# A change to a kernel

A Trainium2 kernel in raw Bass. Each change is traced through the code before it is run; then its result is given, and at the end why.

## The inputs

The reference program's inputs, by name, type and shape:

~~~text
x: float32 [32, 64, 256]
ctx_1024: float32 [32, 1601, 256]
L0_xattn_Wq: float32 [256, 256]
L0_xattn_Wk: float32 [256, 256]
L0_xattn_Wv: float32 [256, 256]
L0_attn_Wq: float32 [256, 64]
L0_attn_Wk: float32 [256, 64]
L0_attn_Wv: float32 [256, 256]
L0_ffn_w1: float32 [1024, 256]
L0_ffn_conv_w: float32 [1024, 1, 3]
L0_ffn_conv_b: float32 [1024]
L0_ffn_w2: float32 [256, 1024]
L1_xattn_W_kv: float32 [256, 512]
L1_xattn_W_q: float32 [256, 256]
L1_xattn_W_proj: float32 [256, 256]
L1_xattn_b_proj: float32 [256]
L1_attn_Wq: float32 [16, 16, 16]
L1_attn_Wk: float32 [16, 16, 16]
L1_attn_Wv: float32 [16, 16, 16]
L1_attn_W_O: float32 [256, 256]
L1_ffn_router_w: float32 [8, 256]
L1_ffn_gate_w: float32 [8, 1024, 256]
L1_ffn_up_w: float32 [8, 1024, 256]
L1_ffn_down_w: float32 [8, 256, 1024]
~~~

## The kernel

This version passes the check below. Parts that the changes do not touch are left out, as marked.

~~~python
from contextlib import ExitStack
import concourse.bass as bass
from concourse import mybir
ALU = mybir.AluOpType
ACT = mybir.ActivationFunctionType
F32 = mybir.dt.float32
F32R = mybir.dt.float32r
I32 = mybir.dt.int32
BF16 = mybir.dt.bfloat16
AX = mybir.AxisListType.X
P = 128
B, S, D = 32, 64, 256
NK = 1601
NKP = NK + 1
TILES = B * S // P
KT = D // P
KEY_TILES = -(-NK // P)
LAST_KEYS = NK - (KEY_TILES - 1) * P
HEADS, HD = 16, 16
PAIRS = HEADS // 2
HPT = P // HD
HID = 1024
HT = HID // P
EXPERTS = 8
CHUNK = 256
CHUNKS = B * S // CHUNK
# ... lines 27 to 30 left out
FFN_STEPS = 4 * CHUNKS + 15
# ... lines 32 to 35 left out
SLOT_TILE = 256
SUBS = SLOT_TILE // P
# ... lines 38 to 40 left out
REGIONS = EXPERTS + 1
# ... lines 42 to 44 left out
VW = HD + 1
# ... lines 46 to 48 left out
KEY_CHUNKS = [(c, min(512, NK - c)) for c in range(0, NK, 512)]
HALF = NKP // 2 + NKP // 2 % 2
MAX_CHUNKS = [(0, 512), (512, HALF - 512), (HALF, 512), (HALF + 512, NKP - HALF - 512)]
PROJ_CHUNKS = [(0, HALF - 400), (HALF - 400, 400), (HALF, 400), (HALF + 400, NKP - HALF - 400)]
CTX_PARTS = 2
MAX_UNITS = 2 * PAIRS
K_PIECES = [("k", o, c) for o in range(KT) for c in range(len(PROJ_CHUNKS))]
V_PIECES = [("v", t, min(t + 2, KEY_TILES)) for t in range(0, KEY_TILES, 2)]
# ... lines 57 to 63 stand in the diff
EXP_P4_AT = (8, 10, 11, PLACES)
COPY_P4T_AT = (9, 11, 12, PLACES + 3)
P4T_AT = (8, 10, 12, PLACES + 2)
O4_AT = (9, 11, 13, PLACES + 3)
O4T_AT = (11, 13, PLACES + 3, PLACES + 5)
WO_AT = PLACES + 6
ROUTE_AT = (PLACES + 9, PLACES + 10)
RANKS_AT = 7
QUERY_AT = (PLACES + 6, PLACES + 7)
QUARTERS = 4
HPQ = HEADS // QUARTERS
# ... lines 75 to 78 left out
def chunk_at(step, at):
    f, late = divmod(step - at, 4)
    return [f] if late == 0 and 0 <= f < CHUNKS else []
def keys_of(t):
    return P if t < KEY_TILES - 1 else LAST_KEYS
class Tally:
# ... lines 85 to 87 left out
    def up(self, n=1):
        self.done += n
        return self.now()
    def now(self, less=0):
        fixed = self.base + self.done - less
        return fixed if self.trip is None else self.trip * self.rate + fixed
# ... lines 94 to 99 left out
def build(nc, io, out):
    ctx = ExitStack()
    with ctx:
# ... lines 103 to 114 left out
        pad_rows = sb("pad_rows", [P, SUBS, ROW])
# ... lines 116 to 129 left out
        head_of = sb("head_of", [P, HPT])
        causal = sb("causal", [P, P])
        cat = sb("cat", [P, D])
        shift = sb("shift", [P, HEADS * S // 2], BF16)
        m8 = sb("m8", [P, 4, 32])
        wo = sb("wo", [P, 4, D])
        w_cp4 = sb("w_cp4", [P, 4, D])
        spread = sb("spread", [P, 4, 32])
        def scope():
            held = ExitStack()
            return held, lambda name, shape, dt=F32: held.enter_context(nc.sbuf_tensor(name, shape, dt))
# ... lines 141 to 144 left out
        xg = [sb_m(f"xg{n}", [P, SUBS, ROW]) for n in range(TOKEN_BUFS)]
# ... lines 146 to 151 left out
        scaled = [sb_m(f"scaled{n}", [P, SUBS, D]) for n in range(2)]
        past = sb_m("past", [P, REGIONS, SLOT_TILES])
# ... lines 154 to 167 left out
        vals = sb_b("vals", [P, 2, KEY_TILES * HEADS * VW + HD])
        k_hi = sb_b("k_hi", [P, 2, KT, NKP], F32R)
        k_lo = sb_b("k_lo", [P, 2, KT, NKP], F32R)
        probs = sb_b("probs", [P, PROBS, HEADS * S])
        qbd_hi = sb_b("qbd_hi", [P, 2, KT, HPT * S], F32R)
        qbd_lo = sb_b("qbd_lo", [P, 2, KT, HPT * S], F32R)
        q_hi = sb_b("q_hi", [P, KT, P], F32R)
        q_lo = sb_b("q_lo", [P, KT, P])
        wkv_hi = sb_b("wkv_hi", [P, KT, 2 * D], F32R)
        wkv_lo = sb_b("wkv_lo", [P, KT, 2 * D], F32R)
# ... lines 178 to 186 left out
        k_hi_at = vals_at + 8 * (KEY_TILES * HEADS * VW + HD)
        k_lo_at = k_hi_at + 4 * row_b
        probs_at = k_lo_at + 4 * row_b
        qbd_hi_at = probs_at + 4 * PROBS * HEADS * S
        qbd_lo_at = qbd_hi_at + 8 * KT * HPT * S
        side_at = qbd_lo_at + 8 * KT * HPT * S + 8 * KT * P + 16 * KT * D
        filled = [0]
        def put(name, shape, dt=F32, at=None):
            if at is not None and whole(at) > filled[0]:
                sb(f"gap_{name}", [P, (whole(at) - filled[0]) // 4])
                filled[0] = whole(at)
            size = 2 if dt is BF16 else 4
# ... lines 199 to 203 left out
        ctxN = put("ctxN", [P, 2, KEY_TILES, D])
# ... lines 205 to 208 left out
        probsAT = put("probsAT", [P, KEY_TILES, P], at=k_lo_at)
# ... lines 210 to 217 left out
        hidden_f.append(put("hidden_f2", [P, HT, CHUNK], at=probs_at + 8 * HEADS * S))
        vout = put("vout", [P, KT, D])
        xf = [put(f"xf{n}", [P, D], at=None if n else qbd_hi_at + 4 * KT * HPT * S) for n in range(TPC)]
# ... lines 221 to 224 left out
        w2q = put("w2q", [P, HT, D], BF16, at=qbd_lo_at + 4 * KT * HPT * S)
# ... lines 226 to 231 left out
        mv_s = put("mv_s", [P, 2])
        rstd_s = put("rstd_s", [P, 2])
# ... lines 234 to 237 left out
        slots_d = nc.dram_tensor("slots_d", (REGIONS * REGION, ROW), F32).ap()
# ... lines 239 to 266 left out
        wkv_raw = probs[:, 0, :]
        def vals_of(n, t):
            all_of = vals[:, n, 0:KEY_TILES * HEADS * VW].rearrange("p (t h d) -> p t h d", h=HEADS, d=VW)
            return all_of[:, t, :, :]
        tile_head = small[:, 88:92]
        def head_in(q, k):
            return HPT * (q // 2) + 4 * (k // 2) + 2 * (q % 2) + k % 2
        def cat_of(q):
            half = cat[:, q // 2 * HPT * HD:(q // 2 + 1) * HPT * HD]
            return half.rearrange("p (r q h e) -> p r q h e", r=2, q=2, e=HD)[:, :, q % 2, :, :]
# ... lines 277 to 288 left out
        S_ = {n: sem(n) for n in """
            first_in weights_in consts_ready ctxT_in ctxN_in ctxB_in wkv_in out_stored
# ... lines 291 to 296 left out
            wkv_hi_ready wkv_lo_ready ctx_hi_ready ctx_lo_ready proj_ps k_raw_ready k_hi_ready k_lo_ready v_ready mx_ps mx_red m8_ready m8T_ps shift_ready
            qB_ps qB_ready q_hi_ready q_lo_ready qbd_hi_ready qbd_lo_ready sc_ps pr_ready pv_done sums_ready den_ps cp_zero cp_in ones_ready attn_ready
            po_ps sqkv_ps sqkv_ready skbd_ready s4_ps s4_masked s4_centred p4_ready p4T_ps p4T_ready o4_ps weighed4_ready o4T_ps cat_ready wo_ps
            logits_ps gates_ready rexp_in rexp_out rsum_ready rsum_ps places_ready acc_ready
            ids_ready mask_ready ranks_ps slots_ready experts_ready pads_in x_spread sum_in tile0_in tile1_in tile2_in raw0_in raw1_in raw2_in
# ... lines 302 to 311 left out
        first_loads = [
            (wqT_raw, io["w_xqT"]), (wkT_raw, io["w_xkT"]), (wv_raw, io["w_xv"]),
            (x[:, :, :], io["x"]), (w1_raw, io["w1T"]), (w2_raw, io["w2T"])]
        loads = [(w[n][:, :, :], io["w_" + n]) for n in WEIGHTS] + [
            (wo[:, :, :], io["w_o"]), (convw[:, :, :], io["conv_w"]), (convb[:, :], io["conv_b"])]
# ... lines 317 to 322 left out
        def _(sp):
            for dst, src in first_loads:
                sp.dma_start(dst, src).then_inc(s.first_in, 16)
            def pair_of(src, i):
                return src[bass.ds(2 * i, 2), :, :].rearrange("b p n -> p b n")
            sp.dma_start(ctxT[:, :, :], pair_of(io["ctxT"], 0)).then_inc(s.ctxT_in, 16)
            for dst, src in loads:
                sp.dma_start(dst, src).then_inc(s.weights_in, 16)
# ... lines 331 to 336 stand in the diff
                sp.wait_ge(s.av_ps, i)
                sp.dma_start(nkeys, pair_of(io["ctxN"], i)).then_inc(s.ctxN_in, 16)
            def load_ctx(n, a):
                sp.wait_ge(s.ctx_lo_ready, (KT * n + a) * CTX_PARTS)
                sp.dma_start(ctx_raw[:, :], io["ctxT"][n, :, a * NKP:(a + 1) * NKP]).then_inc(s.ctxB_in, 16)
            slots_by_sub = slots_d.rearrange("(r i s p) c -> s r p i c", r=REGIONS, s=SUBS, p=P)
            def pad_regions(regions):
                for r in regions:
                    for k in range(SUBS):
                        sp.dma_start(slots_by_sub[k, r], pad_rows[:, k, None, :].broadcast_to([P, REGION // SLOT_TILE, ROW])).then_inc(s.pads_in, 16)
            sp.wait_ge(s.scores_ps, TILES)
            sp.dma_start(ctx_raw[:, :], io["ctxT"][0, :, 0:NKP]).then_inc(s.ctxB_in, 16)
# ... lines 349 to 369 stand in the diff
                      .then_inc(s.ctxB_in, 16)
            def load_tile(i):
                if i >= TOKEN_BUFS:
                    sp.wait_ge(s.xgT_ps, i - TOKEN_BUFS + 1)
                    sp.wait_ge(s.added, 16 * SUBS * (i - TOKEN_BUFS + 1))
                row = sp.value_load(row_u[0:1, i:i + 1], min_val=0, max_val=REGIONS * REGION - SLOT_TILE)
                sp.dma_start(xg[i % TOKEN_BUFS][:, :, :], slots_d[bass.ds(row, SLOT_TILE), :].rearrange("(s p) c -> p s c", p=P))\
                  .then_inc((s.tile0_in, s.tile1_in, s.tile2_in)[i % TOKEN_BUFS], 16)
            def load_unit(u, first):
# ... lines 379 to 381 left out
                sp.dma_start(unit_raw[u % RAWS][:, :], io["experts"][bass.ds(first + u % 2, 1), :, :].rearrange("e p n -> (e p) n"))\
                  .then_inc((s.raw0_in, s.raw1_in, s.raw2_in)[u % RAWS], 16)
            sp.wait_ge(s.proj_ps, B * len(PIECES))
            sp.wait_ge(s.ctx_lo_ready, B * KT * CTX_PARTS)
            sp.wait_ge(s.ctx_hi_ready, B * KT * CTX_PARTS)
            for u in range(2):
                sp.dma_start(unit_raw[u][:, :], io["experts"][u]).then_inc((s.raw0_in, s.raw1_in)[u], 16)
# ... lines 389 to 404 left out
            sp.wait_ge(s.added, 16 * SUBS * SLOT_TILES)
# ... lines 406 to 408 left out
        def _(g):
# ... lines 410 to 425 left out
            g.affine_select(out=head_of[:, :], in_=head_of[:, :], compare_op=ALU.is_ge, fill=0.0, base=0,
                            pattern=[[-HD, HPT]], channel_multiplier=1).then_inc(s.consts_ready, 1)
# ... lines 428 to 430 left out
            g.affine_select(out=head_of[:, :], in_=head_of[:, :], compare_op=ALU.is_ge, fill=0.0, base=HD - 1,
                            pattern=[[HD, HPT]], channel_multiplier=-1).then_inc(s.consts_ready, 1)
# ... lines 433 to 436 left out
            g.memset(w_cp4[:, :, :], 0.0).then_inc(s.cp_zero, 1)
            g.memset(spread[:, :, :], 0.0).then_inc(s.cp_zero, 1)
            g.wait_ge(s.cp_zero, 2)
            for j in range(4):
                g.affine_select(out=spread[:, j, :], in_=spread[:, j, :], compare_op=ALU.not_equal, fill=1.0, base=-(32 * j + HD),
                                pattern=[[0, 32]], channel_multiplier=1).then_inc(s.cp_zero, 1)
# ... lines 443 to 447 left out
            g.iota(pad_rows[:, :, D:ROW].bitcast(I32), pattern=[[P, SUBS], [0, ROW - D]], base=B * S, channel_multiplier=1)\
# ... lines 449 to 452 left out
            def rsqrt(mv=mv, rstd=rstd):
                g.wait_ge(s.ln_var, var.up())
                g.tensor_tensor(rstd[:, 0:1], mv[:, 1:2], eps[:, :], ALU.add).then_inc(s.pool_step, 1)
                g.wait_ge(s.pool_step, step.up())
                g.tensor_tensor(rstd[:, 1:2], rstd[:, 0:1], neghalf[:, :], ALU.pow).then_inc(s.ln_rstd, 1)
            def enter(phase, i, first=0):
                for t in (step, var):
                    t.enter(phase, i, first)
            def leave(phase, n, first=0):
                for t in (step, var):
                    t.leave(phase, n, first)
            def ffn(at):
                for _ in chunk_at(at, 3) + chunk_at(at, 5):
# ... lines 466 to 476 stand in the diff
            scp = Tally(B=2 * KEY_TILES)
            ctp = Tally(B=2 * KT * CTX_PARTS)
            kp = Tally(B=2 * len(K_PIECES))
            xnp = Tally(B=3)
            slots = Tally(B=1)
            xnp.up(TILES + 1)
            bt = (qb, sqk, s4p, scp, ctp, kp, xnp, slots)
            def split_keys(n):
                for p, (_, a, chunk) in enumerate(K_PIECES):
                    c, width = PROJ_CHUNKS[chunk]
                    g.wait_ge(s.k_hi_ready, kp.up())
                    g.tensor_tensor(k_lo[:, n, a, c:c + width], k_raw[p % 2][:, 0:width], k_hi[:, n, a, c:c + width].bitcast(F32),
                                    ALU.subtract).then_inc(s.k_lo_ready, 1)
            def split_ctx(part):
                a, half = divmod(part, CTX_PARTS)
                cols = slice(half * (NKP // CTX_PARTS), (half + 1) * (NKP // CTX_PARTS))
                g.wait_ge(s.ctx_hi_ready, ctp.up())
                g.tensor_tensor(ctx_lo[:, a, cols], ctx_raw[:, cols], ctx_hi[:, a, cols].bitcast(F32), ALU.subtract).then_inc(s.ctx_lo_ready, 1)
            def spread_queries(b):
                for to, part, done in ((qbd_hi, q_hi[:, :, :].bitcast(F32), s.qbd_hi_ready), (qbd_lo, q_lo[:, :, :], s.qbd_lo_ready)):
                    g.tensor_tensor(to[:, b, :, :].rearrange("p a (h q) -> p a h q", h=HPT),
                                    part[:, :, None, b * S:b * S + S].broadcast_to([P, KT, HPT, S]),
                                    head_of[:, None, :, None].broadcast_to([P, KT, HPT, S]), ALU.mult).then_inc(done, 1)
            def split_queries():
                g.wait_ge(s.q_hi_ready, qb.up())
                g.tensor_tensor(q_lo[:, :, :].rearrange("p k t -> p (k t)"), qT.rearrange("p k t -> p (k t)"),
                                q_hi[:, :, :].bitcast(F32).rearrange("p k t -> p (k t)"), ALU.subtract).then_inc(s.q_lo_ready, 1)
# ... lines 504 to 516 left out
            def pool_pair(first, last, ranked):
# ... lines 518 to 521 left out
                if not first:
                    rsqrt()
# ... lines 524 to 538 left out
                if not last:
                    split_ctx(0)
                    split_ctx(1)
                    rsqrt()
                    xnp.up()
                    split_ctx(2)
                    split_ctx(3)
                if not first:
                    rsqrt()
                    xnp.up()
                if not last:
                    split_queries()
                    g.wait_ge(s.sc_ps, scp.now() + KEY_TILES)
                    spread_queries(0)
# ... lines 553 to 575 stand in the diff
                    t.enter("B", i, 2)
                pool_pair(False, False, True)
            leave("B", TILES - 3, 2)
            for t in bt:
                t.leave("B", TILES - 3, 2)
            pool_pair(False, True, True)
            rsqrt()
            g.wait_ge(s.sqkv_ready, sqk.up(3))
# ... lines 584 to 586 left out
            rsqrt()
            scatter()
            def add_tile(i):
                g.wait_ge(s.eo_ready, (i + 1) * SUBS)
                if i == 0:
                    g.wait_ge(s.sum_in, 16)
                else:
                    g.wait_ge(s.added, 16 * SUBS * i)
                for k in range(SUBS):
# ... lines 596 to 600 left out
        def _(act):
            names = dict(xn_ps=dict(A=1, B=3), rexp=dict(B=1), xs_ps=dict(A=1), qk_ps=dict(A=1), nmax=dict(A=1), attT=dict(A=1), qkv=dict(A=1),
                         snmax=dict(A=1), spT=dict(A=1),
                         xqT=dict(F=TPC), rows=dict(F=2), conv=dict(F=HT),
                         proj=dict(B=2 * len(PIECES)), sc=dict(B=2 * KEY_TILES), pv=dict(B=2),
# ... lines 606 to 614 left out
            def copy_xnT(at=0):
                act.wait_ge(s.xn_ps, T["xn_ps"].up())
                act.copy(xnT[:, :, :].rearrange("p k t -> p (k t)"), bank(at, 256)).then_inc(s.xnT_ready, 1)
            act.wait_ge(s.consts_ready, NCONST)
            act.wait_ge(s.fold_ps, 1)
            act.copy(fold[:, :, :].rearrange("p k n -> p (k n)"), bank(0)).then_inc(s.fold_ready, 1)
            act.wait_ge(s.fold_ps, 2)
            act.copy(vout[:, :, :].rearrange("p k n -> p (k n)"), bank(1)).then_inc(s.fold_ready, 1)
            def copy_qkT():
                act.wait_ge(s.qk_ps, T["qk_ps"].up())
                act.copy(qkT[:, :, :].rearrange("p k t -> p (k t)"), bank(0, 256, at=256)).then_inc(s.qk_ready, 1)
            def copy_xsT():
                act.wait_ge(s.xs_ps, T["xs_ps"].up())
                act.copy(xsT[:, :, :].rearrange("p k t -> p (k t)"), bank(0, 256)).then_inc(s.xsT_ready, 1)
            def copy_qkv():
                act.wait_ge(s.qkv_ps, T["qkv"].up())
                act.copy(qk_s, bank(0, 256, slice(0, 64), 256)).then_inc(s.qkv_ready, 1)
                act.copy(v_s, bank(2, 256)).then_inc(s.qkv_ready, 1)
# ... lines 633 to 636 left out
            def copy_pT_s():
                act.wait_ge(s.spT_ps, T["spT"].up())
                act.copy(pT_s, bank(2, P, at=384)).then_inc(s.spT_ready, 1)
            def centre_taps(q):
                f, m = divmod(q, GROUPS)
# ... lines 642 to 646 left out
            def ffn(step):
                for m in range(GROUPS):
                    for f in chunk_at(step, 9 + m):
                        centre_taps(GROUPS * f + m)
                for f in chunk_at(step, 8):
                    act.wait_ge(s.xf_ps, f + 1)
                    act.copy(xsT_hi[:, :, :].rearrange("p k t -> p (k t)"), bank(3)).then_inc(s.xf_hi_ready, 1)
                for f in chunk_at(step, 17):
                    act.wait_ge(s.rows_ps, f + 1)
                    act.copy(rowscale[:, :], bank(3, CHUNK)).then_inc(s.rows_ready, 1)
                for f in chunk_at(step, 13):
                    act.wait_ge(s.taps_done, HT * (f + 1))
                    mine = hidden_f[f % HID_BUFS][:, :, :].rearrange("p j t -> p (j t)")
                    act.activation(mine, mine, ACT.Silu).then_inc(s.silu_done, 1)
                    if step < 2 * TILES:
                        act.activation(reload[:, :], eps[:, :], ACT.Exp)
            def act_pair_a(i):
# ... lines 664 to 672 left out
                act.copy(probsAT[:, 4:8, :].rearrange("p t q -> p (t q)"), bank(6)).then_inc(s.pTa_ready, 1)
                act.wait_ge(s.pT_ps, 4 * i + 4)
                act.copy(probsAT[0:LAST_KEYS, 12, :], bank(0, P, slice(0, LAST_KEYS))).then_inc(s.pTa_ready, 1)
                ffn(2 * i)
# ... lines 677 to 685 left out
                act.copy(attT[:, :, :].rearrange("p k t -> p (k t)"), bank(5, 256)).then_inc(s.attT_ready, 1)
                ffn(2 * i + 1)
# ... lines 688 to 691 left out
            def evac(piece, n):
                act.wait_ge(s.proj_ps, T["proj"].up())
                at = 6 - pieces_evac[0] % 2
                pieces_evac[0] += 1
                kind, a, b = piece
                if kind == "k":
                    c, width = PROJ_CHUNKS[b]
                    p = pieces_evac[0] - 1
                    if p >= 2:
                        act.wait_ge(s.k_lo_ready, T["k_lo"].now() + p - 1)
                    act.copy(k_raw[p % 2][:, 0:width], bank(at, width)).then_inc(s.k_raw_ready, 1)
                    act.copy(k_hi[:, n, a, c:c + width], bank(at, width)).then_inc(s.k_hi_ready, 1)
                elif b - a == 2:
                    act.copy(vals_of(n, slice(a, b))[:, :, :, 0:HD], bank(at).rearrange("p (t h d) -> p t h d", h=HEADS, d=HD)).then_inc(s.v_ready, 1)
                else:
                    act.copy(vals_of(n, a)[0:LAST_KEYS, :, 0:HD], bank(at, D, slice(0, LAST_KEYS)).rearrange("p (h d) -> p h d", d=HD)).then_inc(s.v_ready, 1)
            def round_ctx(part):
                a, half = divmod(part, CTX_PARTS)
                cols = slice(half * (NKP // CTX_PARTS), (half + 1) * (NKP // CTX_PARTS))
                if half == 0:
                    act.wait_ge(s.ctxB_in, T["ctx"].up(16))
                act.copy(ctx_hi[:, a, cols], ctx_raw[:, cols]).then_inc(s.ctx_hi_ready, 1)
            pieces_evac = [0]
            def exp_p4(q):
                act.wait_ge(s.s4_centred, T["s4"].up())
                act.activation(s4[q % 2], s4[q % 2], ACT.Exp, scale=HD ** -0.5).then_inc(s.p4_ready, 1)
            def copy_p4T():
                act.wait_ge(s.p4T_ps, T["p4T"].up())
                act.copy(p4T.rearrange("p h t -> p (h t)"), bank(7)).then_inc(s.p4T_ready, 1)
            def finish(tile):
                if tile == 3:
                    copy_xnT(7)
                if tile == 5:
                    act.wait_ge(s.sqkv_ps, T["sqkv"].up())
                    act.copy(sqT.rearrange("p k t -> p (k t)"), bank(7, 256)).then_inc(s.sqkv_ready, 1)
                    act.copy(skT.rearrange("p k t -> p (k t)"), bank(7, 256, at=256)).then_inc(s.sqkv_ready, 1)
                    act.copy(v4[:, 0:D], bank(6, 256)).then_inc(s.sqkv_ready, 1)
# ... lines 729 to 743 left out
            def query():
                act.wait_ge(s.qB_ps, T["qB"].up())
                act.mul(qT.rearrange("p k t -> p (k t)"), bank(7, 256), HD ** -0.5).then_inc(s.qB_ready, 1)
                act.wait_ge(s.qB_ready, T["qmul"].up())
                act.copy(q_hi[:, :, :].rearrange("p k t -> p (k t)"), qT.rearrange("p k t -> p (k t)")).then_inc(s.q_hi_ready, 1)
            def copy_sums():
                act.wait_ge(s.pv_done, T["pv"].up())
                act.copy(sums_sb[:, :], bank(4, D)).then_inc(s.sums_ready, 1)
            def act_pair(first, last):
                for b in range(2):
                    if last and b == 1:
                        copy_sums()
                    if not (last and b == 1):
# ... lines 757 to 759 left out
                        for piece in PIECES:
                            evac(piece, (b + 1) % 2)
                        T["k_lo"].up(len(K_PIECES))
                    for t in range(KEY_TILES):
# ... lines 764 to 768 left out
                                       ACT.Exp).then_inc(s.pr_ready, 1)
                        if not first:
                            finish(b * PLACES + t)
                        if not last:
                            if t % 2:
                                for part in CTX_AT[b].get(t - 1, ()):
                                    round_ctx(part)
                            prepare(b * PLACES + t)
# ... lines 777 to 802 stand in the diff
            act_pair(True, False)
            with act.Fori(1, TILES - 1) as i:
                enter("B", i, 1)
                act_pair(False, False)
            leave("B", TILES - 2, 1)
            act_pair(False, True)
            copy_sums()
            def round_wide(u):
# ... lines 811 to 813 left out
                act.copy(unit_hi[u % 2][:, 0:UP_GATE], unit_raw[u % RAWS][:, 0:UP_GATE]).then_inc(s.wide_hi, 1)
            def round_down(u):
                if u >= 2:
                    act.wait_ge(s.down_ps, u - 1)
                act.copy(unit_hi[u % 2][:, UP_GATE:UW], unit_raw[u % RAWS][:, UP_GATE:UW]).then_inc(s.down_hi, 1)
            def round_x(i):
# ... lines 820 to 822 left out
                act.copy(xT_hi[i % 2][:, :, :].rearrange("p k t -> p (k t)"), bank(6)).then_inc(s.xg_hi_ready, 1)
# ... lines 824 to 828 left out
            def round_hidden(m):
                u, pair = divmod(m, 2)
# ... lines 831 to 833 left out
                act.copy(h_hi[u % 2][:, 2 * pair:2 * pair + 2, :], hidden[m % 2][:, :, :]).then_inc(s.h_hi_ready, 1)
            round_wide(0)
            for tile in range(PLACES + KEY_TILES):
# ... lines 837 to 853 left out
        def _(pe):
            names = dict(xn=dict(A=1), xnT=dict(A=1), places=dict(), qB_sb=dict(), mask=dict(), xs=dict(A=1), xsT=dict(A=1), qk=dict(A=1), probsA=dict(A=1), pT=dict(A=4),
# ... lines 856 to 858 left out
                         qbd=dict(B=2), pr=dict(B=2 * KEY_TILES),
                         attn=dict(B=2), sums=dict(B=2), sqkv=dict(B=3), skbd=dict(B=QUARTERS), s4_masked=dict(B=QUARTERS), p4=dict(B=QUARTERS), p4T=dict(B=QUARTERS),
                         weighed4=dict(B=QUARTERS), cat=dict(B=QUARTERS), x_done=dict(A=2, F=TPC, B=3),
                         ctx=dict(A=16), ctxB=dict(B=2 * KT * CTX_PARTS))
# ... lines 863 to 916 left out
            def hidden_group(q):
                f, m = divmod(q, GROUPS)
# ... lines 919 to 930 left out
            def ffn(step):
                for m in range(GROUPS):
                    for f in chunk_at(step, 9 + m):
                        hidden_group(GROUPS * f + m)
                for f in chunk_at(step, 8):
                    pe.wait_ge(s.xf_ready, TPC * (f + 1))
                    if f >= 2:
                        pe.wait_ge(s.diag_ready, TPC * (f - 1))
                    for a in range(KT):
                        for k in range(TPC):
                            mm = pe.transpose(bank(3, P, at=a * CHUNK + k * P), xf[k][:, a * P:a * P + P], ident[:, :])
                    mm.then_inc(s.xf_ps, 1)
                for f in chunk_at(step, 15):
                    pe.wait_ge(s.hmax_ready, TPC * (f + 1))
                    if f:
                        pe.wait_ge(s.x_done, added(f - 1))
                    for k in range(TPC):
                        mm = pe.transpose(bank(3, P, at=k * P), hmax[:, k * P:k * P + P], ident[:, :])
                    mm.then_inc(s.hmaxT_ps, 1)
                for f in chunk_at(step, 17):
                    pe.wait_ge(s.diag_ready, TPC * (f + 1))
                    for k in range(TPC):
                        mm = pe.matmul(bank(3, P, at=k * P), ones[:, :], diag[:, k, :], start=True, stop=True)
                    mm.then_inc(s.rows_ps, 1)
                for f in chunk_at(step, 18):
                    pe.wait_ge(s.hq_ready, f + 1)
                    for k in range(TPC):
                        for j in range(HT):
                            mm = pe.matmul(bank(3, D, at=k * D), hq[:, j, k * P:k * P + P], w2q[:, j, :], start=j == 0, stop=j == HT - 1)
                    mm.then_inc(s.o_ps, 1)
                    T["x_done"].up(TPC)
            def pe_pair_a(i):
# ... lines 963 to 976 left out
                ffn(2 * i)
                pe.wait_ge(s.probsA_ready, T["probsA"].up())
                for t in range(KEY_TILES):
                    to = (5, 6, 7, 0)[t // 4]
                    if t == KEY_TILES - 1 and not first:
                        pe.wait_ge(s.qkv_ready, T["qkv"].up(2))
                    mm = pe.transpose(bank(to, P, slice(0, keys_of(t)), (t % 4) * P), probsA[:, t * P:t * P + keys_of(t)], ident[:, :])
                    if t % 4 == 3 or t == KEY_TILES - 1:
# ... lines 985 to 988 left out
                for t in range(KEY_TILES):
# ... lines 990 to 994 left out
                    for b in range(2):
                        mm = pe.matmul(bank(4, D, slice(b * S, b * S + S)), probsAT[rows, t, b * S:b * S + S], ctxN[rows, b, t, :],
                                       start=t == 0, stop=t == KEY_TILES - 1)
# ... lines 998 to 1010 left out
                ffn(2 * i + 1)
# ... lines 1012 to 1026 left out
            ffn(2 * TILES)
# ... lines 1028 to 1031 left out
            ffn(2 * TILES + 1)
            ffn(2 * TILES + 2)
            count = [0]
            def project(piece, n):
                kind, a, b = piece
                at = 6 - count[0] % 2
                count[0] += 1
                p = count[0] - 1
                if p >= 2 and p - 2 < len(K_PIECES):
                    pe.wait_ge(s.k_hi_ready, T["k_sb"].now() + p - 1)
                elif p >= 2:
                    pe.wait_ge(s.v_ready, T["v_sb"].now() + p - 1 - len(K_PIECES))
                if kind == "k":
                    c, width = PROJ_CHUNKS[b]
                    cols = slice(a * P, a * P + P)
                    for k in range(KT):
                        pe.matmul(bank(at, width), wkv_hi[:, k, cols], ctx_hi[:, k, c:c + width], start=k == 0, stop=False)
                        pe.matmul(bank(at, width), wkv_hi[:, k, cols], ctx_lo[:, k, c:c + width], start=False, stop=False)
                        mm = pe.matmul(bank(at, width), wkv_lo[:, k, cols], ctx_hi[:, k, c:c + width], start=False, stop=k == KT - 1)
                else:
                    for t in range(a, b):
                        rows = slice(0, keys_of(t))
                        keys = slice(t * P, t * P + keys_of(t))
                        to = bank(at, D, rows, (t - a) * D)
                        for k in range(KT):
                            pe.matmul(to, ctx_hi[:, k, keys], wkv_hi[:, k, D:2 * D], start=k == 0, stop=False)
                            pe.matmul(to, ctx_hi[:, k, keys], wkv_lo[:, k, D:2 * D], start=False, stop=False)
                            mm = pe.matmul(to, ctx_lo[:, k, keys], wkv_hi[:, k, D:2 * D], start=False, stop=k == KT - 1)
                mm.then_inc(s.proj_ps, 1)
            def maxima(n, u):
                pair, half = divmod(u, 2)
# ... lines 1063 to 1070 left out
            def weigh(n, t):
                rows = slice(0, keys_of(t))
                pe.wait_ge(s.pr_ready, T["pr"].up())
                for g in range(4):
                    for j in range(4):
                        h = 4 * g + j
                        mine = (t * HEADS + h) * VW
                        mm = pe.matmul(bank(4, S, slice(32 * j, 32 * j + 32), g * S), vals[rows, n, mine:mine + 32],
                                       probs[rows, t % PROBS, at_head(h):at_head(h) + S],
                                       start=t == 0 and g == 0, stop=t == KEY_TILES - 1, skip_group_check=True)
                if t == KEY_TILES - 1:
# ... lines 1082 to 1089 left out
            def finish(place, ranked, queries):
# ... lines 1091 to 1104 left out
                if place == 0:
                    pe.wait_ge(s.attn_ready, T["attn"].up(2))
                    pe.wait_ge(s.cp_in, 16 * (HEADS + 1))
                    for k in range(4):
                        mm = pe.matmul(bank(7, D), attn4[:, k, :], w_cp4[:, k, :], start=k == 0, stop=k == 3)
# ... lines 1110 to 1145 left out
                if place in O4_AT:
# ... lines 1147 to 1153 left out
                    for k in range(HPQ):
                        mine = head_in(q, k) * HD
                        mm = pe.matmul(bank(5, P, slice(32 * k, 32 * k + 32)), v4[:, mine:mine + 2 * HD], p4T[:, k, :],
# ... lines 1157 to 1184 left out
            def pe_batch(n, first, last, ranked):
                ahead = not (last and n == 1)
                pieces = list(PIECES) if ahead else []
# ... lines 1188 to 1193 left out
                if ahead:
                    pe.wait_ge(s.ctx_lo_ready, T["ctxB"].up(KT * CTX_PARTS))
                for u in range(MAX_UNITS):
                    maxima(n, u)
                    if not (first and n == 0):
                        if u == 0:
                            weigh(1 - n, KEY_TILES - 1)
                        if u == 2:
                            end_batch(1 - n)
                    if ahead and u in PIECE_AFTER:
                        project(pieces.pop(0), 1 - n)
                T["mx"].up(MAX_UNITS)
                if ahead:
                    project(pieces.pop(0), 1 - n)
# ... lines 1208 to 1210 left out
                for piece in pieces:
                    project(piece, 1 - n)
# ... lines 1213 to 1217 left out
                def scores(t):
# ... lines 1219 to 1225 left out
                    for a in range(KT):
                        for keys_part, queries in ((k_hi, qbd_hi), (k_hi, qbd_lo), (k_lo, qbd_hi)):
                            for r, part in halves:
                                mm = pe.matmul(bank(2 * (t % 2) + r, 256, rows, a * 256), keys_part[part, n, a, keys],
                                               queries[part, n, a, r * 256:r * 256 + 256], start=False, stop=keys_part is k_lo, skip_group_check=True)
                    mm.then_inc(s.sc_ps, 1)
                def beside(place):
# ... lines 1233 to 1236 left out
                for t in range(0, KEY_TILES, 2):
                    for one in range(t, min(t + 2, KEY_TILES)):
                        scores(one)
                    beside(n * PLACES + t)
                    if t:
                        weigh(n, t - 2)
                        weigh(n, t - 1)
                    beside(n * PLACES + t + 1)
            def pe_pair(first, last, ranked):
                for n in range(2):
                    pe_batch(n, first, last, ranked)
            prepare(QUERY_AT[0])
# ... lines 1249 to 1261 stand in the diff
            for i in range(1, TILES - 1):
                pe_pair(False, False, i >= 2)
            pe_pair(False, True, True)
            weigh(1, KEY_TILES - 1)
            end_batch(1)
            for place in range(ROUTE_AT[1] + 1):
                finish(place, True, False)
# ... lines 1269 to 1275 left out
            def transpose_tile(i):
# ... lines 1277 to 1279 left out
                for k in range(KT):
                    for n in range(SUBS):
# ... lines 1282 to 1303 left out
            def down(u):
                _, _, out_hi = unit_parts(unit_hi[u % 2])
                _, _, out_lo = unit_parts(unit_lo[u % 2])
                i, half = divmod(u, 2)
                pe.wait_ge(s.h_lo_ready, 2 * (u + 1))
                pe.wait_ge(s.down_lo, u + 1)
                for n in range(SUBS):
                    if not half and i:
                        pe.wait_ge(s.eo_ready, (i - 1) * SUBS + n + 1)
# ... lines 1313 to 1327 left out
        def _(v):
# ... lines 1329 to 1351 left out
            def normalize(xi, xn=xn[:, :], mv=mv, rstd=rstd):
                v.wait_ge(s.ln_rstd, T["rstd"].up())
                return v.tensor_scalar(xn, xi, mv[:, 0:1], rstd[:, 1:2], ALU.subtract, ALU.mult)
# ... lines 1355 to 1367 left out
            for n, (r, q) in enumerate(((w1_raw, w1q), (w2_raw, w2q))):
                v.tensor_scalar(r, r, small[:, 82 + n:83 + n], MAGIC, ALU.mult, ALU.add).then_inc(s.vec_step, 1)
                v.wait_ge(s.vec_step, own())
                v.tensor_scalar(r, r, MAGIC, 1.0, ALU.subtract, ALU.min).then_inc(s.vec_step, 1)
# ... lines 1372 to 1374 left out
            def norm_s(xi):
                v.wait_ge(s.x_done, T["x_done"].now())
                v.tensor_copy(carrier_v[:, :], eps[:, :])
                moments(xi, stat_s, mv_s)
                normalize(xi, xs[:, :], mv_s, rstd_s).then_inc(s.xs_ready, 1)
# ... lines 1380 to 1402 left out
            def quantise_x(t):
                f, k = divmod(t, TPC)
# ... lines 1405 to 1408 left out
                stepped(v.tensor_scalar(xf[k][:, :], x[:, t, :], mv_f[:, 0:1], rstd_f[:, 1:2], ALU.subtract, ALU.mult))
# ... lines 1410 to 1417 left out
                v.tensor_scalar(xf[k][:, :], xf[k][:, :], MAGIC, x_step[:, one], ALU.subtract, ALU.mult).then_inc(s.xf_ready, 1)
            def rest_of_xf(f):
                v.wait_ge(s.xf_hi_ready, f + 1)
                v.tensor_tensor(xsT_lo[:, :, :].rearrange("p k t -> p (k t)"), bank(3),
                                xsT_hi[:, :, :].bitcast(F32).rearrange("p k t -> p (k t)"), ALU.subtract).then_inc(s.xf_lo_ready, 1)
            def side_taps(q):
                f, m = divmod(q, GROUPS)
# ... lines 1425 to 1451 left out
            def scale_hidden(f):
# ... lines 1453 to 1455 left out
                v.tensor_scalar(hq[:, :, :], mine, MAGIC, MAGIC, ALU.add, ALU.subtract).then_inc(s.hq_ready, 1)
# ... lines 1457 to 1462 left out
            def ffn(step):
                for f in chunk_at(step, 8):
                    rest_of_xf(f)
                for m in range(GROUPS):
                    for f in chunk_at(step, 9 + m):
                        side_taps(GROUPS * f + m)
                for f in chunk_at(step, 17):
                    scale_hidden(f)
                for f in chunk_at(step, 18):
                    add_ffn(f)
                for f in chunk_at(step, 15):
                    hidden_steps(f)
                for k in range(TPC):
                    for f in chunk_at(step, 3 + 2 * k):
                        moments_f(TPC * f + k)
                    for f in chunk_at(step, 13 + k):
                        hidden_max(f, k)
                for k in range(TPC):
                    for f in chunk_at(step, 4 + 2 * k):
                        quantise_x(TPC * f + k)
            def vec_pair_a(i):
                first, xi = i == 0, x[:, i, :]
                if not first:
                    norm_s(x[:, i - 1, :])
                    ffn(2 * i - 1)
# ... lines 1488 to 1498 left out
                ffn(2 * i)
# ... lines 1500 to 1505 left out
                    add_s(x[:, i - 1, :])
                v.wait_ge(s.outA_ps, T["outA"].up())
                v.tensor_tensor(xi, bank(7, D), xi, ALU.add).then_inc(s.x_done, 1)
                T["x_done"].up()
            vec_pair_a(0)
            v.wait_ge(s.weights_in, WEIGHTS_IN)
            for i in range(1, TILES):
# ... lines 1513 to 1518 stand in the diff
            ffn(2 * TILES + 1)
# ... lines 1520 to 1528 stand in the diff
            def tile_of_x(i):
                return x[:, bass.ds(i, 1), :].rearrange("p a n -> p (a n)")
            def end_batch(b):
                v.wait_ge(s.den_ps, T["den"].up())
                mine = attn4[:, :, b * S:b * S + S]
                v.reciprocal(mine, bank(7, D).rearrange("p (g q) -> p g q", g=4)).then_inc(s.vec_step, 1)
                v.wait_ge(s.vec_step, own())
                v.tensor_tensor(mine, sums_sb[:, :].rearrange("p (g q) -> p g q", g=4), mine, ALU.mult).then_inc(s.attn_ready, 1)
            def maxima(b, first):
                for u in range(MAX_UNITS):
                    pair, half = divmod(u, 2)
# ... lines 1540 to 1550 left out
                v.scalar_tensor_tensor(sh8[:, 1, :], bank(2, P), -1.0, sh8[:, 0, :], ALU.mult, ALU.subtract)\
# ... lines 1552 to 1567 left out
            def centre(q):
# ... lines 1569 to 1571 left out
                v.tensor_tensor(s4[q % 2], s4[q % 2], s4_max[:, :, None].broadcast_to([P, HPQ, P]), ALU.subtract).then_inc(s.s4_centred, 1)
# ... lines 1573 to 1583 left out
            def divide(q):
                v.wait_ge(s.vec_step, T["step"].now())
                v.wait_ge(s.o4T_ps, T["o4T"].up())
                v.tensor_tensor(cat_of(q), bank(7, P).rearrange("p (r h x) -> p r h x", r=2, x=32)[:, :, :, 0:HD],
                                s4_inv[q % 2].rearrange("p (r h) -> p r h", r=2)[:, :, :, None].broadcast_to([P, 2, 2, HD]), ALU.mult)\
# ... lines 1589 to 1617 left out
            def finish(window, xi, numbers, ranked, spread):
# ... lines 1619 to 1667 left out
                if window == PLACES + 8:
                    if spread is not None:
# ... lines 1670 to 1672 left out
                if window == PLACES + 10:
# ... lines 1674 to 1676 left out
                    v.tensor_scalar(logits, bank(7, EXPERTS), logit_max, None, ALU.subtract).then_inc(s.rexp_in, 1)
# ... lines 1678 to 1681 left out
            def vec_pair(before, after, numbers, ranked):
                spread = T["spread"].up(32) if ranked else None
                for b in range(2):
                    maxima(b, before is None)
                    for t in range(0, KEY_TILES, 2):
                        if before is not None:
                            finish(b * PLACES + t, before, numbers, ranked, spread)
                        if after is not None:
# ... lines 1690 to 1698 left out
            with v.Fori(2, TILES - 1) as i:
# ... lines 1700 to 1703 left out
            def rest_of_wide(u):
                v.wait_ge(s.wide_hi, u + 1)
                v.tensor_tensor(unit_lo[u % 2][:, 0:UP_GATE], unit_raw[u % RAWS][:, 0:UP_GATE],
                                unit_hi[u % 2][:, 0:UP_GATE].bitcast(F32), ALU.subtract).then_inc(s.wide_lo, 1)
# ... lines 1708 to 1721 left out
            v.tensor_scalar(tiles_of, counts, MAGIC, MAGIC, ALU.add, ALU.subtract).then_inc(s.vec_step, 1)
# ... lines 1723 to 1729 left out
            v.tensor_tensor(past[:, 1:REGIONS, :], ends[:, :, None].broadcast_to([P, EXPERTS, SLOT_TILES]),
                            tile_row[:, None, :].broadcast_to([P, EXPERTS, SLOT_TILES]), ALU.is_le).then_inc(s.vec_step, 1)
            v.wait_ge(s.vec_step, own())
            v.tensor_reduce(expert_f[:, :], past[:, 1:REGIONS, :].rearrange("p e i -> p i e"), AX, ALU.add).then_inc(s.vec_step, 1)
            v.wait_ge(s.vec_step, own())
            v.tensor_scalar(expert_u[:, :], expert_f[:, :], float(EXPERTS - 1), 2.0, ALU.min, ALU.mult).then_inc(s.experts_ready, 1)
            v.tensor_tensor(chosen[:, :, :], past[:, 1:REGIONS, :], tiles_of[:, :, None].broadcast_to([P, EXPERTS, SLOT_TILES]), ALU.mult).then_inc(s.vec_step, 1)
# ... lines 1737 to 1744 left out
            v.tensor_tensor(chosen[:, :, :], past[:, 0:EXPERTS, :], past[:, 1:REGIONS, :], ALU.subtract).then_inc(s.vec_step, 1)
# ... lines 1746 to 1752 left out
            def rest_of_x(i):
                v.wait_ge(s.xg_hi_ready, i + 1)
                v.tensor_tensor(xT_lo[i % 2][:, :, :].rearrange("p k t -> p (k t)"), bank(6),
                                xT_hi[i % 2][:, :, :].bitcast(F32).rearrange("p k t -> p (k t)"), ALU.subtract).then_inc(s.xg_lo_ready, 1)
# ... lines 1757 to 1763 left out
            def rest_of_hidden(m):
                u, pair = divmod(m, 2)
                v.wait_ge(s.h_hi_ready, m + 1)
                v.tensor_tensor(h_lo[u % 2][:, 2 * pair:2 * pair + 2, :], hidden[m % 2][:, :, :],
                                h_hi[u % 2][:, 2 * pair:2 * pair + 2, :].bitcast(F32), ALU.subtract).then_inc(s.h_lo_ready, 1)
            def rest_of_down(u):
                v.wait_ge(s.down_hi, u + 1)
                v.tensor_tensor(unit_lo[u % 2][:, UP_GATE:UW], unit_raw[u % RAWS][:, UP_GATE:UW],
                                unit_hi[u % 2][:, UP_GATE:UW].bitcast(F32), ALU.subtract).then_inc(s.down_lo, 1)
            def scale_output(i):
                v.wait_ge(s.down_ps, 2 * i + 2)
                if i >= 2:
                    v.wait_ge(s.added, 16 * SUBS * (i - 1))
                for n in range(SUBS):
# ... lines 1778 to 1794 left out
def kernel(**inputs):
# ... lines 1796 to 1802 left out
    def by_head(m):
        out = np.zeros((P, KT, P), m.dtype)
        for h in range(HEADS):
            r = (h % HPT) * HD
            out[r:r + HD, h // HPT, r:r + HD] = m[h]
# ... lines 1808 to 1811 left out
    ctxN = np.zeros((B, KEY_TILES * P, D), ctx.dtype)
    ctxN[:, :NK] = ctx
    ctxN = ctxN.reshape(B, KEY_TILES, P, D).transpose(0, 2, 1, 3)
# ... lines 1815 to 1819 left out
    arrays = {
        "x": a["x"].reshape(TILES, P, D).transpose(1, 0, 2),
        "ctxT": ctxT.reshape(B, P, KT * NKP),
        "ctxN": ctxN.reshape(B, P, KEY_TILES * D),
# ... lines 1824 to 1827 left out
        "w_kv": rows(a["L1_xattn_W_kv"]).reshape(P, -1), "w_cq": rows(a["L1_xattn_W_q"]), "w_cp": rows(a["L1_xattn_W_proj"]),
        "b_p": np.broadcast_to(a["L1_xattn_b_proj"], (P, D)),
# ... lines 1830 to 1835 left out
    fed, io = {}, {}
    for name, m in arrays.items():
        fed[f"in_{name}"] = np.ascontiguousarray(m)
        io[name] = nc.dram_tensor(f"in_{name}", m.shape, mb.dt.from_np(m.dtype), kind="ExternalInput").ap()
    out = nc.dram_tensor("out", (P, TILES, D), F32, kind="ExternalOutput").ap()
    build(nc, io, out)
    got = run_bass_kernel_spmd(nc, [fed], core_ids=[0]).results[0]["out"]
    return np.ascontiguousarray(got.transpose(1, 0, 2)).reshape(B, S, D)
~~~

## The check

Each version is built for the chip and then run in the instruction-level simulator with its race detector on. The run must end, and the outputs must be finite and agree with the reference within bounds. A version can fail by a data race, a semaphore race, a deadlock, NaN or inf, wrong values, a read of memory that it has not written, or a refusal by the build. The simulator fills memory that was never written with NaN and refuses most reads of bytes that still belong to an earlier tile.

## Change 1, to the kernel above

~~~diff
--- before.py
+++ after.py
@@ -57,7 +57,7 @@
 PIECES = K_PIECES + V_PIECES
 PIECE_AFTER = (0, 2, 3, 4, 5, 7, 9, 10, 12, 13, 15)
 CTX_AT = {0: (0,), 2: (1,), 8: (2,), 10: (3,)}, {0: (0,), 2: (1,), 6: (2, 3)}
-BESIDE_FFN = list(range(2 * TILES + 4, FFN_STEPS)) + [None] * (len(PIECES) - FFN_STEPS + 2 * TILES + 4)
+BESIDE_FFN = [(2 * TILES + 4 + n, PIECES[2 * n:2 * n + 2]) for n in range(FFN_STEPS - 2 * TILES - 4)]
 PROBS = 4
 PLACES = KEY_TILES + 1
 S4_AT = (6, 8, 10, 12)
@@ -331,6 +331,11 @@
             sp.wait_ge(s.fold_ps, 2)
             nkeys = ctxN[:, :, :, :].rearrange("p b t n -> p b (t n)")
             sp.dma_start(nkeys, pair_of(io["ctxN"], 0)).then_inc(s.ctxN_in, 16)
+            sp.wait_ge(s.cp_zero, 6)
+            for h in range(HEADS):
+                g, j = divmod(h, 4)
+                sp.dma_start(w_cp4[32 * j:32 * j + HD, g, :], io["w_cp"][h % HPT * HD:h % HPT * HD + HD, h // HPT, :]).then_inc(s.cp_in, 16)
+            sp.dma_start(w_cp4[HD:HD + 1, 0, :], io["b_p"][0:1, :]).then_inc(s.cp_in, 16)
             with sp.Fori(1, TILES) as i:
                 sp.wait_ge(s.scores_ps, i)
                 sp.dma_start(ctxT[:, :, :], pair_of(io["ctxT"], i)).then_inc(s.ctxT_in, 16)
@@ -349,21 +354,19 @@
             sp.wait_ge(s.pT_ps, 4 * TILES)
             sp.dma_start(wkv_raw, io["w_kv"]).then_inc(s.wkv_in, 16)
             load_ctx(0, 1)
-            sp.wait_ge(s.cp_zero, 6)
-            for h in range(HEADS):
-                g, j = divmod(h, 4)
-                sp.dma_start(w_cp4[32 * j:32 * j + HD, g, :], io["w_cp"][h % HPT * HD:h % HPT * HD + HD, h // HPT, :]).then_inc(s.cp_in, 16)
-            sp.dma_start(w_cp4[HD:HD + 1, 0, :], io["b_p"][0:1, :]).then_inc(s.cp_in, 16)
+            load_ctx(1, 0)
+            load_ctx(1, 1)
             sp.wait_ge(s.ids_ready, 4)
-            pad_regions(range(0, 3))
-            load_ctx(1, 0)
+            pad_regions(range(0, 1))
+            load_ctx(2, 0)
+            pad_regions(range(1, 3))
+            load_ctx(2, 1)
             pad_regions(range(3, 5))
-            load_ctx(1, 1)
+            load_ctx(3, 0)
             pad_regions(range(5, 7))
-            load_ctx(2, 0)
+            load_ctx(3, 1)
             pad_regions(range(7, 9))
-            load_ctx(2, 1)
-            with sp.Fori(3, B) as n:
+            with sp.Fori(4, B) as n:
                 for a in range(KT):
                     sp.wait_ge(s.ctx_lo_ready, n * (KT * CTX_PARTS) + a * CTX_PARTS)
                     sp.dma_start(ctx_raw[:, :], io["ctxT"][bass.ds(n, 1), :, a * NKP:(a + 1) * NKP].rearrange("b p n -> (b p) n"))\
@@ -466,11 +469,12 @@
                     rsqrt(mv_f, rstd_f)
             rsqrt()
             rsqrt()
-            for i in range(1, TILES + 1):
+            for i in range(1, TILES):
                 rsqrt(mv_s, rstd_s)
                 ffn(2 * i - 1)
                 if i < TILES - 1:
                     rsqrt()
+            rsqrt(mv_s, rstd_s)
             qb = Tally(B=1)
             sqk = Tally(B=3)
             s4p = Tally(B=QUARTERS)
@@ -553,23 +557,25 @@
                 scp.up(2 * KEY_TILES)
             split_ctx(0)
             split_ctx(1)
-            for at in range(2 * TILES + 1, FFN_STEPS):
-                ffn(at)
-            rsqrt()
+            ffn(2 * TILES - 1)
             g.wait_ge(s.av_ps, TILES)
             split_ctx(2)
             split_ctx(3)
+            ffn(2 * TILES + 1)
+            rsqrt()
             g.wait_ge(s.so_ps, TILES)
-            g.memset(vals[:, :, :], 1.0).then_inc(s.ones_ready, 1)
+            for n in range(2):
+                g.memset(vals[:, n, 0:KEY_TILES * HEADS * VW].rearrange("p (t d) -> p t d", d=VW)[:, :, HD:VW], 1.0).then_inc(s.ones_ready, 1)
+                g.memset(vals[:, n, KEY_TILES * HEADS * VW:], 1.0).then_inc(s.ones_ready, 1)
             split_queries()
             spread_queries(0)
             split_keys(0)
             for part in range(KT * CTX_PARTS):
                 split_ctx(part)
-            g.wait_ge(s.pads_in, 16 * SUBS * REGIONS)
             g.wait_ge(s.x_done, XDONE_F)
             pool_pair(True, False, False)
             pool_pair(False, False, False)
+            g.wait_ge(s.pads_in, 16 * SUBS * REGIONS)
             with g.Fori(2, TILES - 1) as i:
                 enter("B", i, 2)
                 for t in bt:
@@ -777,26 +783,26 @@
             round_ctx(0)
             round_ctx(1)
             copy_xsT()
+            act.wait_ge(s.wkv_in, 16)
+            act.copy(wkv_hi[:, :, :].rearrange("p k n -> p (k n)"), wkv_raw).then_inc(s.wkv_hi_ready, 1)
             copy_qkv()
             ffn(2 * TILES)
             exp_s()
             copy_pT_s()
-            ffn(2 * TILES + 1)
-            act.wait_ge(s.wkv_in, 16)
-            act.copy(wkv_hi[:, :, :].rearrange("p k n -> p (k n)"), wkv_raw).then_inc(s.wkv_hi_ready, 1)
-            ffn(2 * TILES + 2)
             round_ctx(2)
             round_ctx(3)
+            ffn(2 * TILES + 1)
+            ffn(2 * TILES + 2)
             copy_xnT(7)
             ffn(2 * TILES + 3)
             query()
             T["qbd"].up()
-            act.wait_ge(s.ones_ready, 1)
+            act.wait_ge(s.ones_ready, 4)
             pieces_evac[0] = 0
-            for piece, step in zip(PIECES, BESIDE_FFN):
-                if step is not None:
-                    ffn(step)
-                evac(piece, 0)
+            for step, beside in BESIDE_FFN:
+                ffn(step)
+                for piece in beside:
+                    evac(piece, 0)
             T["k_lo"].up(len(K_PIECES))
             for part in range(KT * CTX_PARTS):
                 round_ctx(part)
@@ -1249,13 +1255,13 @@
             ffn(2 * TILES + 3)
             prepare(QUERY_AT[1])
             count[0] = 0
-            for piece, step in zip(PIECES, BESIDE_FFN):
-                if step is not None:
-                    ffn(step)
-                if piece == PIECES[0]:
-                    pe.wait_ge(s.wkv_lo_ready, 1)
-                    pe.wait_ge(s.ctx_lo_ready, T["ctxB"].up(KT * CTX_PARTS))
-                project(piece, 0)
+            for step, beside in BESIDE_FFN:
+                ffn(step)
+                for piece in beside:
+                    if piece == PIECES[0]:
+                        pe.wait_ge(s.wkv_lo_ready, 1)
+                        pe.wait_ge(s.ctx_lo_ready, T["ctxB"].up(KT * CTX_PARTS))
+                    project(piece, 0)
             T["k_sb"].up(len(K_PIECES))
             T["v_sb"].up(len(V_PIECES))
             pe_pair(True, False, False)
@@ -1513,6 +1519,9 @@
                 vec_pair_a(i)
             norm_s(x[:, TILES - 1, :])
             ffn(2 * TILES - 1)
+            v.wait_ge(s.wkv_hi_ready, 1)
+            v.tensor_tensor(wkv_lo[:, :, :].rearrange("p k n -> p (k n)"), wkv_raw,
+                            wkv_hi[:, :, :].bitcast(F32).rearrange("p k n -> p (k n)"), ALU.subtract).then_inc(s.wkv_lo_ready, 1)
             mask_s()
             ffn(2 * TILES)
             add_s(x[:, TILES - 1, :])
@@ -1520,9 +1529,6 @@
             moments(x[:, 0, :])
             normalize(x[:, 0, :]).then_inc(s.xn_ready, 1)
             ffn(2 * TILES + 2)
-            v.wait_ge(s.wkv_hi_ready, 1)
-            v.tensor_tensor(wkv_lo[:, :, :].rearrange("p k n -> p (k n)"), wkv_raw,
-                            wkv_hi[:, :, :].bitcast(F32).rearrange("p k n -> p (k n)"), ALU.subtract).then_inc(s.wkv_lo_ready, 1)
             for step in range(2 * TILES + 3, FFN_STEPS):
                 ffn(step)
             v.wait_ge(s.x_done, XDONE_F)
~~~

### Trace

1. The diff in order.
 - `BESIDE_FFN` becomes (step, up to two pieces) entries.
 - SP: the 17 `w_cp4` loads move before the phase A loop. The `load_ctx` and `pad_regions` order changes, and the loop starts at 4.
 - Pool: the last trip is peeled, with `rsqrt(mv_s, rstd_s)` alone. `split_ctx(0..3)` are placed around `ffn(31)` and `ffn(33)`. The fill of `vals` is narrowed to four memsets. The `pads_in` wait moves later.
 - ACT: the `wkv_hi` copy and `round_ctx(2)`, `round_ctx(3)` move earlier. The `ones_ready` wait becomes 4. The piece loop is regrouped.
 - PE: the piece loop is regrouped.
 - Vector: `wkv_lo` moves before `mask_s`.

2. `BESIDE_FFN`: TILES=16, CHUNKS=8, FFN_STEPS=47. The steps are 36 to 46, eleven entries. There are 8 K pieces and 7 V pieces, 15 in all. n=0 takes pieces 0 and 1, n=3 takes 6 and 7, n=7 takes piece 14 alone, and n=8 to 10 take none. ACT and PE walk the same list, so each piece appears once on both. In `project`, p=2 waits `k_hi_ready` for piece 0, which ACT evacuates after `ffn(36)`. ACT's `evac` of p=2 waits one `k_lo_ready`, from Pool's `split_keys(0)`. Pool reaches that without needing any later ffn step. No cycle appears.

3. SP order: can `w_cp4` loads block? `cp_zero` gets two memsets plus four selects, 6, all in Pool's opening. `w_cp4` comes from the plain `sb`, and PE still waits `16 * (HEADS + 1)` = 272. Closed.

4. Context loads: `load_ctx(1,0)` waits 4, `(1,1)` waits 6, `(2,0)` 8, `(2,1)` 10, `(3,0)` 12, `(3,1)` 14. The loop's first wait, n=4, a=0, is 4*4=16; its last, n=31, a=1, is 126. Pool yields 4 before the pieces and 4 after `split_keys(0)`; the pair supplies the later ones (`ctp` has rate 8 per pair). The pads need only `ids_ready` and the waits before them. Pool now waits for `16 * SUBS * REGIONS` = 288 after two pairs, both called with `ranked` False. The ranked pairs start in the loop after it. By the second pair ctx_lo has passed 14, so SP has issued region 8. Pads cannot deadlock against the contexts.

5. Pool's `rsqrt` order: `ln_var` is shared by three statistics. Vector makes moments as `norm_s(x[15])`, `ffn(31)`, `ffn(33)`, then `moments(x[:, 0, :])`. Pool now does `rsqrt(mv_s, rstd_s)`, `ffn(31)`, `ffn(33)`, `rsqrt()`. `chunk_at(31,3)` gives f=7 and `chunk_at(33,5)` gives f=7; no later at matches, so dropping steps 34 to 46 loses nothing. The order agrees.

6. Does the earlier `split_ctx` or `wkv_lo` make a cycle? Pool's `split_ctx(0)` needs ACT's `round_ctx(0)`, which precedes `copy_xsT` and needs only the load after `scores_ps`. Vector's `wkv_hi_ready` wait needs ACT past `copy_xsT`, which needs `xs_ready`, already issued in `norm_s`. `wkv_in` needs `pT_ps` 64, earlier. Pool's `split_ctx(2)` needs ACT past `copy_pT_s`, thus Vector's `mask_s`; the quantising in Vector's `ffn(32)` needs Pool's `ffn(31)`, issued before. No cycle. Whether `wkv_hi` lies over live self-attention tensors depends on placements left out.

7. The fill of `vals`. The old line wrote `vals[:, :, :]`, all bytes. The new ones write column 16 of each 17-wide group for 13*16=208 groups, and the 16-element tail. `ones_ready` gets 2 per n, 4 in all, matching ACT. Operands are SBUF memsets on Pool, legal.

8. Who writes the other columns? `evac` for a pair writes `vals_of(n, slice(a, b))[:, :, :, 0:HD]` on all partitions for tiles 0 to 11. The last piece (12,13) writes `vals_of(n, a)[0:LAST_KEYS, :, 0:HD]`; LAST_KEYS = 1601-1536 = 65. So tile 12, partitions 65 to 127, columns 0 to 15 of each head, now has no visible writer under the name `vals`.

9. Does anything read them? For t=12, `rows = slice(0, keys_of(t))` is 0:65, so its own reads stay within. But `vals[rows, n, mine:mine + 32]` is 32 wide while a group is 17. First, t=0, h=0 reads elements 0 to 31, spilling 15 into head 1, all written. Middle, t=5, h=15: mine=95*17=1615, spilling into tile 6 head 0, written on 128 rows. For t=11, h=15: mine=(11*16+15)*17=3247, reading 3247 to 3278. Tile 12 starts at 12*16*17=3264, so elements 3264 to 3278 are tile 12, head 0, columns 0 to 14. `keys_of(11)` is 128, so partitions 65 to 127 are read. The last, t=12, h=15, reads 17 own and 15 of the tail, which is filled.

10. Does a line close this? The old full memset put 1.0 there; the retained memsets touch column 16 (element 3280) and the tail from 3536. Nothing else printed writes `vals`. The bytes lie in the phase B scope, whose space phase A tensors placed by `put` (`ctxN`, `probsAT` and others) shared, so they hold earlier tensors' data or nothing. Under the check either is a refused read or NaN. The product goes to PSUM partitions 32*3+17 to 32*3+31 of bank 4, junk rows; `copy_sums` copies all 128 partitions and zero weights would hide finite junk, but not NaN. The read itself happens first, in batch 0's `weigh(0, 11)`, and again for n=1.

11. Weighing: loads, pads, tallies and regrouped pieces close. The `weigh` spill at t=11 reads bytes of tile 12 that the narrowed fill no longer writes, on every schedule. Finite leftovers accepted by the simulator would let it pass, since those rows meet zeros. The forecast is a read of unwritten or earlier-tensor memory.

Verdict before the run: it reads memory that it has not written, or goes out of bounds (chance of passing: 27 in 100).

### Result

The version read memory that it had not written, or went out of bounds.

~~~text
RuntimeError: Attempt to read data for sbuf tensor vals (id: 78) accessed memory that's potentially conflicting with
  - ctxN (line 104, 
~~~

## Trying a fix

Steps 8 to 10 found this. The cut message names a read of `vals` over bytes still belonging to `ctxN`: likely `weigh(0, 11)`, elements 3264 to 3278, partitions 65 to 127. Those bytes need a fill before `ones_ready`; starting the contiguous fill at tile 12 supplies it for both n.

~~~diff
--- before.py
+++ after.py
@@ -566,6 +566,6 @@
             g.wait_ge(s.so_ps, TILES)
             for n in range(2):
-                g.memset(vals[:, n, 0:KEY_TILES * HEADS * VW].rearrange("p (t d) -> p t d", d=VW)[:, :, HD:VW], 1.0).then_inc(s.ones_ready, 1)
-                g.memset(vals[:, n, KEY_TILES * HEADS * VW:], 1.0).then_inc(s.ones_ready, 1)
+                g.memset(vals[:, n, 0:(KEY_TILES - 1) * HEADS * VW].rearrange("p (t d) -> p t d", d=VW)[:, :, HD:VW], 1.0).then_inc(s.ones_ready, 1)
+                g.memset(vals[:, n, (KEY_TILES - 1) * HEADS * VW:], 1.0).then_inc(s.ones_ready, 1)
             split_queries()
             spread_queries(0)
~~~

The strided fill now covers 192 groups and the contiguous one elements 3264 to 3551, without overlap, so tile 12 is written on all 128 partitions. Four increments remain, and ACT overwrites partitions 0 to 64 only after all four. The patch adds no wait. The remaining risk is a second fault hidden by the first, such as the earlier `wkv_hi` and `wkv_lo` writes landing on live phase A tensors whose placements are left out. Chance of passing: 85 in 100.

The patched version passed the check.

The pass confirms that a write to tile 12 was what the failing version lacked; the patched version was not run on a chip. It does not prove which instruction made the refused read, which the try rightly calls likely. The patch cures the fault without a wait or an increment. It gives back part of the narrowing: the contiguous fill grows from 16 to 288 elements per n. By the printed reads, a memset of tile 12, head 0, columns 0 to 14, beside the narrowed ones would also do, but that was not run.

## Why change 1 failed

The deciding rule, that the simulator refuses most reads of bytes still belonging to an earlier tensor, comes from the message and from the check's own description. Before the change, `g.memset(vals[:, :, :], 1.0)` wrote every byte that a 32-wide read of `weigh` could reach, beyond what `evac` fills.

On a chip the stray values reach output rows 17 to 31 of a 32-row group, whose `w_cp4` and `spread` rows are 0, so finite leftovers vanish and a NaN would not. What lies under the second half of `vals` is not printed, so harm is unclear; not run.

The trace in hindsight. Steps 8 to 10 decided it, and they hold. On step 10's doubt over whose bytes these are, the message names `ctxN`; the rest of its list is cut. Step 6 left open the placement of `wkv_hi` over phase A tensors; the patched version keeps that move, so in the simulator it raised no objection. Step 4 rested partly on the unprinted parts of `pool_pair`; the patched version keeps the new order of loads and pads as well, and its run ended.

To carry over. When a whole-buffer fill is narrowed to the columns that need its value, list every read wider than its own group, and check the last partial tile's missing rows, where a full-height neighbour's read can spill.
